# A change to a kernel

A Trainium2 kernel in Tile for eight cores. Each change is traced through the code before it is run; then its result is given, and at the end why.

## The inputs

From the reference program:

~~~python
kernel_name = 'mk_prb_d1_jaxref_r8_142960'
~~~

The reference program's inputs, by name, type and shape, before any split over the cores:

~~~text
L0_attn_x: bfloat16 [8, 1024, 128]
L0_attn_qkv_w: bfloat16 [128, 384]
L0_attn_qkv_b: bfloat16 [384]
L0_attn_gate_w: bfloat16 [128, 128]
L0_attn_gate_b: bfloat16 [128]
L0_attn_ln_g: bfloat16 [128]
L0_attn_ln_b: bfloat16 [128]
L0_ffn_router_w: bfloat16 [8, 128]
L0_ffn_router_b: bfloat16 [8]
L0_ffn_temperature: bfloat16 [1]
L0_ffn_wg: bfloat16 [8, 128, 256]
L0_ffn_wp: bfloat16 [8, 128, 256]
L0_ffn_wo: bfloat16 [8, 256, 128]
~~~

## The kernel

This version passes the check below.

~~~python
import math
from concourse import mybir
from concourse.libnrt import PhysicalAddress, get_dma_mask_from_physical, logical_to_physical_core_id
F32 = mybir.dt.float32
BF16 = mybir.dt.bfloat16
AF = mybir.ActivationFunctionType
ALU = mybir.AluOpType
AX = mybir.AxisListType
LN_EPS = 1e-5
DEN_EPS = 1e-6
GATE_EPS = 1e-8
def _core(arm, rank):
    logical = arm.logical - arm.logical % 8 + rank
    return PhysicalAddress.from_phys(logical_to_physical_core_id(logical, arm.node_id_4), node_id=arm.node_id_4)
def input_shard_spec():
    return {"L0_attn_x": (("core_a", "core_b", "hbm"), None, None)}
def kernel(tc, ins, outs):
    nc = tc.nc
    x_d = ins["L0_attn_x"]
    out = outs[0]
    T, D, E, FF, J = 1024, 128, 8, 256, 8
    with tc.sbuf_pool(name="const", bufs=1) as cp, tc.sbuf_pool(name="work", bufs=2) as wp, \
            tc.sbuf_pool(name="small", bufs=1) as sp, \
            tc.psum_pool(name="psm", bufs=6) as psm, tc.psum_pool(name="pso", bufs=1) as pso:
        def med(name, shape, dt=F32):
            return psm.tile(shape, dt, tag="m", name=name)
        def rtr(name, shape, dt=F32):
            return pso.tile(shape, dt, tag="o1", name=name)
        x_nat = cp.tile([128, J, D], BF16, name="x_nat")
        xs_src = x_d[0].rearrange("(c p i) d -> p c (i d)", p=128, i=2)
        xv = x_nat[:].rearrange("p (c i) d -> p c (i d)", i=2)
        vec = cp.tile([32, 128], BF16, name="vec")
        rbt = cp.tile([128, 16], BF16, name="rbt")
        wqkv = cp.tile([128, 512], BF16, name="wqkv")
        vec2 = cp.tile([32, 128], BF16, name="vec2")
        row = cp.tile([1, 256], BF16, name="row")
        qb = ins["L0_attn_qkv_b"]
        vlg = cp.tile([1, 128], BF16, name="vlg")
        wg = cp.tile([128, E, FF], BF16, name="wg")
        wgs = ins["L0_ffn_wg"].rearrange("e d f -> d e f")
        nc.sync.dma_start(out=xv[:, 0:2, :], in_=xs_src[:, 0:2, :])
        nc.sync.dma_start(out=vec[0:8, :], in_=ins["L0_ffn_router_w"][:, :])
        nc.sync.dma_start(out=xv[:, 2:4, :], in_=xs_src[:, 2:4, :])
        nc.sync.dma_start(out=rbt[:, 8:9], in_=ins["L0_ffn_temperature"][:].unsqueeze(0).to_broadcast([128, 1]))
        nc.sync.dma_start(out=vlg[:, :], in_=ins["L0_attn_ln_g"][:].unsqueeze(0))
        nc.sync.dma_start(out=wqkv[:, 0:384], in_=ins["L0_attn_qkv_w"][:, :])
        nc.sync.dma_start(out=wqkv[:, 384:512], in_=ins["L0_attn_gate_w"][:, :])
        nc.sync.dma_start(out=rbt[:, 0:8], in_=ins["L0_ffn_router_b"][:].unsqueeze(0).to_broadcast([128, 8]))
        nc.sync.dma_start(out=vec2[0:1, :], in_=ins["L0_attn_ln_b"][:].unsqueeze(0))
        nc.sync.dma_start(out=vec2[1:2, :], in_=ins["L0_attn_gate_b"][:].unsqueeze(0))
        nc.sync.dma_start(out=vec2[2:5, :], in_=qb.rearrange("(a d) -> a d", a=3))
        nc.sync.dma_start(out=row[0:1, :], in_=qb[128:384].unsqueeze(0))
        wpj = cp.tile([128, E, FF], BF16, name="wpj")
        wo = cp.tile([128, E, 2, D], BF16, name="wo")
        wps = ins["L0_ffn_wp"].rearrange("e d f -> d e f")
        wos = ins["L0_ffn_wo"].rearrange("e (c p) d -> p e c d", p=128)
        for dst, src in ((wg, wgs), (wpj, wps), (wo, wos)):
            for h in range(2):
                s = slice(4 * h, 4 * h + 4)
                nc.sync.dma_start(out=dst[:, s], in_=src[:, s])
        def smt(name, shape, dt=F32):
            return sp.tile(shape, dt, name=name)
        identf = cp.tile([128, 128], F32, name="identf")
        ident = cp.tile([128, 128], BF16, name="ident")
        warm = cp.tile([128, 512], BF16, name="warm")
        mask = cp.tile([128, 2, 2, 128], BF16, name="mask")
        ones = cp.tile([128, 512], BF16, name="ones")
        onesf = cp.tile([128, 128], F32, name="onesf")
        onesd = cp.tile([128, 128], BF16, name="onesd")
        vaug = cp.tile([128, J, D + 1], BF16, name="vaug")
        cst = cp.tile([128, 4], F32, name="cst")
        dmy = cp.tile([128, 1], F32, name="dmy")
        V, A, G, PE = nc.vector, nc.scalar, nc.gpsimd, nc.tensor
        H = [slice(0, 512), slice(512, 1024)]
        brow = smt("brow", [128, 256], BF16)
        def bj(a):
            return a.unsqueeze(2).to_broadcast([128, J, E])
        def be(a):
            return a.unsqueeze(1).to_broadcast([128, J, E])
        ET = mybir.EngineType
        order = tc.manual_schedule(engines={ET.PE, ET.Activation, ET.DVE, ET.Pool})
        order.__enter__()
        V.memset(ident[:], 1.0)
        G.affine_select(out=ident[:], in_=ident[:], compare_op=ALU.is_equal, fill=0.0, base=0,
                        pattern=[[-1, 128]], channel_multiplier=1)
        V.memset(warm[:], 0.0)
        V.memset(cst[:, 0:1], LN_EPS)
        V.memset(cst[:, 1:2], LN_EPS * LN_EPS)
        V.memset(cst[:, 2:3], math.log(2.0))
        A.activation(out=dmy[:], in_=cst[:, 0:1], func=AF.Sqrt)
        warm_ps = pso.tile([128, 512], F32, tag="o1", name="warm_ps")
        for _ in range(4):
            PE.matmul(out=warm_ps[:], lhsT=warm[:, 0:128], rhs=warm[:], start=True, stop=True)
        V.memset(onesd[:], 1.0 / D)
        V.memset(onesf[:], 1.0)
        V.memset(vaug[:, :, D:D + 1], 1.0)
        V.memset(ones[:], 1.0)
        G.memset(brow[:], 0.0)
        V.tensor_copy(out=identf[:], in_=ident[:])
        G.memset(mask[:], 1.0)
        G.affine_select(out=mask[:], in_=mask[:], compare_op=ALU.is_ge, fill=0.0, base=0,
                        pattern=[[0, 2], [0, 2], [1, 128]], channel_multiplier=-1)
        G.affine_select(out=mask[:, 1, 0, :], in_=mask[:, 1, 0, :], compare_op=ALU.is_ge, fill=0.0, base=-1,
                        pattern=[[1, 128]], channel_multiplier=-1)
        st = smt("st", [128, J, 6])
        xrT = cp.tile([128, J, 128], BF16, name="xrT")
        pv = rtr("pv", [128, 8], BF16)
        PE.transpose(out=pv[:], in_=vec[0:8, :], identity=ident[0:8, 0:8])
        mu, var, dm = smt("mu", [128, J]), smt("var", [128, J]), smt("dm", [128, J])
        rwT, itemp, wc = smt("rwT", [128, 8], BF16), smt("itemp", [128, 1]), smt("wc", [128, 8])
        w3, bT = smt("w3", [128, 24], BF16), smt("bT", [128, 8])
        raw_ps = {}
        def raw_t(h):
            pt = med("pt", [128, 4, 128], BF16)
            for jj in range(4):
                PE.transpose(out=pt[:, jj, :], in_=x_nat[:, 4 * h + jj, :], identity=ident[:])
            raw_ps[h] = pt
        def raw_t_copy(h):
            A.copy(out=xrT[:, 4 * h:4 * h + 4, :], in_=raw_ps[h][:])
        def bn(j):
            V.bn_stats(out=st[:, j, :], in_=x_nat[:, j, :])
        def warmup(n):
            wt = med("warm_t", [128, 512])
            for _ in range(n):
                PE.matmul(out=wt[:], lhsT=warm[:, 0:128], rhs=warm[:], start=True, stop=True)
        sqs, rstd, s2, ms2 = smt("sqs", [128, 2, J]), smt("rstd", [128, J]), smt("s2", [128, J]), smt("ms2", [128, J])
        xn2 = cp.tile([128, J, D], BF16, name="xn2")
        xnT = cp.tile([128, T], BF16, name="xnT")
        lngc, cols, lnb = smt("lngc", [128, 1]), smt("cols", [128, 8]), smt("lnb", [128, 1], BF16)
        wqs, pws = smt("wqs", [128, 512], BF16), smt("pws", [128, 8])
        HJ = [slice(0, 4), slice(4, 8)]
        def var1(h):
            V.tensor_tensor(out=dm[:, HJ[h]], in0=st[:, HJ[h], 1], in1=st[:, HJ[h], 4], op=ALU.subtract)
            V.tensor_tensor(out=var[:, HJ[h]], in0=st[:, HJ[h], 2], in1=st[:, HJ[h], 5], op=ALU.add)
        def var2(h):
            V.scalar_tensor_tensor(out=dm[:, HJ[h]], in0=dm[:, HJ[h]], scalar=0.25, in1=dm[:, HJ[h]],
                                   op0=ALU.mult, op1=ALU.mult)
        def var3(h):
            V.scalar_tensor_tensor(out=var[:, HJ[h]], in0=var[:, HJ[h]], scalar=1.0 / D, in1=dm[:, HJ[h]],
                                   op0=ALU.mult, op1=ALU.add)
        def sqrt2(h):
            A.activation(out=sqs[:, 1, HJ[h]], in_=var[:, HJ[h]], func=AF.Sqrt, bias=cst[:, 1:2], scale=1.0 + LN_EPS)
        def s2_step(h):
            V.reciprocal(out=s2[:, HJ[h]], in_=sqs[:, 1, HJ[h]])
        def mu_step(h):
            G.tensor_tensor(out=mu[:, HJ[h]], in0=st[:, HJ[h], 1], in1=st[:, HJ[h], 4], op=ALU.add)
        def ms2_step(h):
            V.scalar_tensor_tensor(out=ms2[:, HJ[h]], in0=mu[:, HJ[h]], scalar=-0.5, in1=s2[:, HJ[h]],
                                   op0=ALU.mult, op1=ALU.mult)
        def xn2_step(eng, j):
            eng.tensor_scalar(out=xn2[:, j, :], in0=x_nat[:, j, :], scalar1=s2[:, j:j + 1],
                              scalar2=ms2[:, j:j + 1], op0=ALU.mult, op1=ALU.add)
        def mm_xnT(h):
            pt = med("pt", [128, 512], BF16)
            for jj in range(4):
                PE.transpose(out=pt[:, jj * 128:(jj + 1) * 128], in_=xn2[:, 4 * h + jj, :], identity=ident[:])
            return pt
        bcol = smt("bcol", [128, 4])
        qT = cp.tile([128, T], BF16, name="qT")
        kT = cp.tile([128, T], BF16, name="kT")
        th = cp.tile([128, T], F32, name="th")
        kk = cp.tile([128, T], F32, name="kk")
        ek = cp.tile([128, T], F32, name="ek")
        eqx = cp.tile([128, T], F32, name="eqx")
        qpos = cp.tile([128, 512], F32, name="qpos")
        pgs, pks, pqs, pvs = {}, {}, {}, {}
        def mm_gate(h):
            pgs[h] = med("pg", [128, 512])
            PE.matmul(out=pgs[h][:], lhsT=wqs[:, 384:512], rhs=xnT[:, H[h]], start=True, stop=True)
        def mm_k(h):
            pks[h] = med("pk", [128, 512])
            PE.matmul(out=pks[h][:], lhsT=wqs[:, 128:256], rhs=xnT[:, H[h]], start=True, stop=False)
            PE.matmul(out=pks[h][:], lhsT=brow[:, 0:128], rhs=ones[:], start=False, stop=True)
        def mm_q(h):
            pqs[h] = pso.tile([128, 512], F32, tag="o0", name="pq1") if h else med("pq", [128, 512])
            PE.matmul(out=pqs[h][:], lhsT=wqs[:, 0:128], rhs=xnT[:, H[h]], start=True, stop=True)
        def mm_v(h):
            pvs[h] = med("pvv", [128, 4, 128])
            for jj in range(4):
                j = 4 * h + jj
                o = pvs[h][:, jj, :]
                PE.matmul(out=o, lhsT=xnT[:, j * 128:(j + 1) * 128], rhs=wqs[:, 256:384],
                          start=(jj == 0), stop=False, skip_group_check=True)
                PE.matmul(out=o, lhsT=ones[:, 0:128], rhs=brow[:, 128:256], start=False, stop=(jj == 3),
                          skip_group_check=True)
        def a_tanh(h):
            A.activation(out=th[:, H[h]], in_=pgs[h][:], func=AF.Tanh, scale=0.5, bias=bcol[:, 2:3])
        def v_kk(h):
            V.scalar_tensor_tensor(out=kk[:, H[h]], in0=th[:, H[h]], scalar=1.0, in1=pks[h][:],
                                   op0=ALU.add, op1=ALU.mult)
        def g_mk(h):
            G.tensor_scalar(out=ek[:, H[h]], in0=kk[:, H[h]], scalar1=0.0, scalar2=None, op0=ALU.min)
            G.tensor_scalar(out=kk[:, H[h]], in0=kk[:, H[h]], scalar1=0.0, scalar2=None, op0=ALU.max)
        def a_rk(h):
            A.activation(out=ek[:, H[h]], in_=kk[:, H[h]], func=AF.Relu, scale=-0.5)
        def a_ek(h):
            A.activation(out=ek[:, H[h]], in_=ek[:, H[h]], func=AF.Exp, scale=0.5 if h == 0 else -1.0,
                         bias=cst[:, 2:3])
        def v_kT(h):
            V.scalar_tensor_tensor(out=kT[:, H[h]], in0=kk[:, H[h]], scalar=2.0, in1=ek[:, H[h]],
                                   op0=ALU.add, op1=ALU.max)
        def g_pk(h):
            G.tensor_scalar(out=kk[:, H[h]], in0=kk[:, H[h]], scalar1=0.0, scalar2=None, op0=ALU.max)
        def g_kT(h):
            G.tensor_tensor(out=kT[:, H[h]], in0=kk[:, H[h]], in1=ek[:, H[h]], op=ALU.add)
        def a_rq(h):
            A.activation(out=eqx[:, H[h]], in_=pqs[h][:], func=AF.Relu, scale=-1.0, bias=bcol[:, 0:1])
        def a_eq(h):
            A.activation(out=eqx[:, H[h]], in_=eqx[:, H[h]], func=AF.Exp, scale=-1.0)
        def a_pq(h):
            A.activation(out=qpos[:], in_=pqs[h][:], func=AF.Relu, bias=bcol[:, 3:4])
        def g_qT(h):
            G.tensor_tensor(out=qT[:, H[h]], in0=qpos[:], in1=eqx[:, H[h]], op=ALU.add)
        def v_qT(h):
            V.scalar_tensor_tensor(out=qT[:, H[h]], in0=pqs[h][:], scalar=bcol[:, 1:2], in1=eqx[:, H[h]],
                                   op0=ALU.add, op1=ALU.max)
        def a_v(h):
            A.copy(out=vaug[:, 4 * h:4 * h + 4, 0:D], in_=pvs[h][:])
        rg = cp.tile([128, 2, E, 2, 512], BF16, name="rg")
        pgm = {}
        def mm_g(b, k):
            pgm[b, k] = med("pgm", [128, 512])
            PE.matmul(out=pgm[b, k][:], lhsT=wg[:, k // 2, (k % 2) * 128:(k % 2 + 1) * 128],
                      rhs=xnT[:, H[b]], start=True, stop=True)
        def a_g(b, k):
            A.activation(out=rg[:, b, k // 2, k % 2, :], in_=pgm[b, k][:], func=AF.Relu)
        gq = [(b, k) for b in range(2) for k in range(2 * E)]
        gpos = [0, 0]
        def gm(n):
            for _ in range(n):
                if gpos[0] < len(gq):
                    mm_g(*gq[gpos[0]])
                    gpos[0] += 1
        def ga(n):
            for _ in range(n):
                if gpos[1] < gpos[0]:
                    a_g(*gq[gpos[1]])
                    gpos[1] += 1
        def pje(a):
            return a.rearrange("p j e -> p (j e)")
        def pej(a):
            return a.rearrange("p j e -> p e j")
        raw_t(0)
        A.copy(out=rwT[:], in_=pv[:])
        pw = rtr("pw", [128, 8])
        PE.matmul(out=pw[:], lhsT=onesd[:], rhs=rwT[:], start=True, stop=True)
        A.copy(out=pws[:], in_=pw[:])
        raw_t_copy(0)
        raw_t(1)
        warmup(3)
        for j in range(4):
            bn(j)
        var1(0)
        bn(4)
        var2(0)
        mu_step(0)
        bn(5)
        var3(0)
        sqrt2(0)
        raw_t_copy(1)
        G.tensor_tensor(out=wc[:], in0=rwT[:], in1=pws[:], op=ALU.subtract)
        G.tensor_copy(out=w3[:, 0:8], in_=wc[:])
        G.tensor_tensor(out=wc[:], in0=wc[:], in1=w3[:, 0:8], op=ALU.subtract)
        G.tensor_copy(out=w3[:, 8:16], in_=wc[:])
        G.tensor_tensor(out=w3[:, 16:24], in0=wc[:], in1=w3[:, 8:16], op=ALU.subtract)
        V.tensor_scalar(out=itemp[:], in0=rbt[:, 8:9], scalar1=0.1, scalar2=None, op0=ALU.max)
        bn(6)
        V.reciprocal(out=itemp[:], in_=itemp[:])
        bn(7)
        s2_step(0)
        var1(1)
        ms2_step(0)
        var2(1)
        mu_step(1)
        var3(1)
        xn2_step(V, 1)
        xn2_step(G, 2)
        A.activation(out=xn2[:, 0, :], in_=x_nat[:, 0, :], func=AF.Identity, scale=s2[:, 0:1], bias=ms2[:, 0:1])
        sqrt2(1)
        A.activation(out=sqs[:, 0, :], in_=var[:], func=AF.Sqrt, bias=cst[:, 0:1])
        xn2_step(V, 3)
        pr = pso.tile([128, J, 24], F32, tag="o0", name="pr")
        for j in range(J):
            PE.matmul(out=pr[:, j, :], lhsT=xrT[:, j, :], rhs=w3[:], start=(j == 0), stop=(j == J - 1),
                      skip_group_check=True)
        warmup(3)
        plg = med("plg", [128, 1], BF16)
        PE.transpose(out=plg[:], in_=vlg[0:1, :], identity=ident[0:1, 0:1])
        G.tensor_scalar(out=bT[:], in0=rbt[:, 0:8], scalar1=itemp[:], scalar2=None, op0=ALU.mult)
        A.activation(out=dmy[:], in_=sqs[:, 1, 0:1], func=AF.Exp, scale=0.0)
        px0 = mm_xnT(0)
        prs, sc, rm = smt("prs", [128, J, E]), smt("sc", [128, J, E]), smt("rm", [128, J])
        rsT = smt("rsT", [128, J])
        V.tensor_reduce(out=prs[:], in_=pr[:].rearrange("p j (s e) -> p j e s", s=3), axis=AX.X, op=ALU.add)
        s2_step(1)
        V.reciprocal(out=rstd[:], in_=sqs[:, 0, :])
        ms2_step(1)
        V.tensor_scalar(out=rsT[:], in0=rstd[:], scalar1=itemp[:], scalar2=None, op0=ALU.mult)
        for j in (6, 7):
            xn2_step(G, j)
        V.tensor_tensor(out=sc[:], in0=prs[:], in1=bj(rsT[:]), op=ALU.mult)
        pb = med("pb", [128, 8], BF16)
        PE.transpose(out=pb[:, 0:5], in_=vec2[0:5, :], identity=ident[0:5, 0:5])
        V.tensor_copy(out=lnb[:], in_=pb[:, 0:1])
        V.tensor_copy(out=cols[:, 0:5], in_=pb[:, 0:5])
        pbias = med("pbias", [128, 2])
        PE.matmul(out=pbias[:, 0:1], lhsT=wqkv[:, 0:128], rhs=lnb[:], start=True, stop=False, skip_group_check=True)
        PE.matmul(out=pbias[:, 1:2], lhsT=wqkv[:, 384:512], rhs=lnb[:], start=False, stop=True, skip_group_check=True)
        pbr = pso.tile([1, 256], F32, tag="o0", name="pbr")
        PE.matmul(out=pbr[:], lhsT=lnb[:], rhs=wqkv[:, 128:384], start=True, stop=False)
        PE.matmul(out=pbr[:], lhsT=ones[0:1, 0:1], rhs=row[0:1, :], start=False, stop=True)
        A.copy(out=brow[0:1, :], in_=pbr[:])
        V.tensor_tensor(out=sc[:], in0=sc[:], in1=be(bT[:]), op=ALU.add)
        V.tensor_copy(out=xnT[:, H[0]], in_=px0[:])
        V.tensor_reduce(out=rm[:], in_=sc[:], axis=AX.X, op=ALU.max)
        V.tensor_copy(out=lngc[:], in_=plg[:])
        xn2_step(V, 4)
        warmup(1)
        V.tensor_tensor(out=sc[:], in0=sc[:], in1=bj(rm[:]), op=ALU.subtract)
        xn2_step(V, 5)
        V.tensor_scalar(out=wqs[:], in0=wqkv[:], scalar1=lngc[:], scalar2=None, op0=ALU.mult)
        gm(2)
        pst = rtr("pst", [64, 128])
        PE.transpose(out=pst[:], in_=pje(sc[:]), identity=identf[:])
        px1 = mm_xnT(1)
        mm_gate(0)
        Ex = smt("Ex", [128, J, E])
        m64, cm = smt("m64", [64, 1]), smt("cm", [128, E])
        ga(1)
        A.activation(out=Ex[:], in_=sc[:], func=AF.Exp)
        A.copy(out=xnT[:, H[1]], in_=px1[:])
        V.tensor_reduce(out=m64[:], in_=pst[:], axis=AX.X, op=ALU.max)
        V.tensor_tensor(out=bcol[:, 2:3], in0=pbias[:, 1:2], in1=cols[:, 1:2], op=ALU.add)
        V.tensor_scalar(out=bcol[:, 2:3], in0=bcol[:, 2:3], scalar1=0.5, scalar2=None, op0=ALU.mult)
        V.scalar_tensor_tensor(out=bcol[:, 0:1], in0=pbias[:, 0:1], scalar=-1.0, in1=cols[:, 2:3],
                               op0=ALU.mult, op1=ALU.subtract)
        qf, mr, rs1 = smt("qf", [128, J]), smt("mr", [128, J]), smt("rs1", [128, J])
        base = cp.tile([128, J, D], F32, name="base")
        G.tensor_tensor(out=qf[:], in0=rstd[:], in1=rstd[:], op=ALU.mult)
        G.tensor_tensor(out=mr[:], in0=mu[:], in1=rstd[:], op=ALU.mult)
        G.tensor_scalar(out=rs1[:], in0=rstd[:], scalar1=1.0, scalar2=None, op0=ALU.add)
        G.tensor_tensor(out=qf[:], in0=qf[:], in1=var[:], op=ALU.mult)
        G.tensor_scalar(out=mr[:], in0=mr[:], scalar1=-0.5, scalar2=None, op0=ALU.mult)
        G.tensor_scalar(out=qf[:], in0=qf[:], scalar1=LN_EPS, scalar2=None, op0=ALU.add)
        def g_base0(js):
            for j in js:
                G.tensor_scalar(out=base[:, j, :], in0=x_nat[:, j, :], scalar1=rs1[:, j:j + 1],
                                scalar2=mr[:, j:j + 1], op0=ALU.mult, op1=ALU.add)
        r, rsum, c = smt("r", [128, J]), smt("rsum", [128, J]), smt("c", [128, E])
        K, Q, PP = (smt(n, [128, J, E]) for n in ("K", "Q", "PP"))
        rs, eq, srt = smt("rs", [128, J]), smt("eq", [128, J, E]), smt("srt", [128, J, 8])
        def colsum():
            pc = rtr("pc", [128, J, E])
            PE.matmul(out=pje(pc[:]), lhsT=onesf[:], rhs=pje(PP[:]), start=True, stop=True)
            return pc
        def colnorm(pc):
            V.tensor_reduce(out=c[:], in_=pej(pc[:]), axis=AX.X, op=ALU.add)
            V.reciprocal(out=c[:], in_=c[:])
            V.tensor_tensor(out=Q[:], in0=PP[:], in1=be(c[:]), op=ALU.mult)
        def rownorm():
            V.tensor_reduce(out=rsum[:], in_=Q[:], axis=AX.X, op=ALU.add)
            V.reciprocal(out=r[:], in_=rsum[:])
            V.tensor_tensor(out=PP[:], in0=Q[:], in1=bj(r[:]), op=ALU.mult)
        a_tanh(0)
        pmb = rtr("pmb", [128, J, E])
        PE.matmul(out=pje(pmb[:]), lhsT=m64[:].to_broadcast([64, 128]), rhs=identf[0:64, 0:64], start=True, stop=True)
        gm(1)
        mm_gate(1)
        mm_k(0)
        mm_q(0)
        V.tensor_reduce(out=rsum[:], in_=Ex[:], axis=AX.X, op=ALU.add)
        V.reciprocal(out=r[:], in_=rsum[:])
        V.tensor_scalar(out=bcol[:, 1:2], in0=bcol[:, 0:1], scalar1=-1.0, scalar2=1.0, op0=ALU.mult, op1=ALU.add)
        V.tensor_scalar(out=bcol[:, 3:4], in0=bcol[:, 0:1], scalar1=-1.0, scalar2=None, op0=ALU.mult)
        V.tensor_reduce(out=cm[:], in_=pej(pmb[:]), axis=AX.X, op=ALU.max)
        V.tensor_tensor(out=sc[:], in0=sc[:], in1=be(cm[:]), op=ALU.subtract)
        A.activation(out=K[:], in_=sc[:], func=AF.Exp)
        a_tanh(1)
        ga(1)
        a_rq(0)
        a_eq(0)
        ga(1)
        V.tensor_tensor(out=PP[:], in0=K[:], in1=bj(r[:]), op=ALU.mult)
        pc = colsum()
        v_kk(0)
        g_mk(0)
        gm(1)
        mm_k(1)
        gm(1)
        warmup(1)
        ga(1)
        colnorm(pc)
        rownorm()
        pc = colsum()
        v_kk(1)
        mm_q(1)
        gm(2)
        a_ek(0)
        g_kT(0)
        ga(1)
        a_rk(1)
        a_ek(1)
        ga(2)
        colnorm(pc)
        gm(2)
        rownorm()
        pc = colsum()
        g_pk(1)
        v_qT(0)
        k_nat = cp.tile([128, 6, D], BF16, name="k_nat")
        mm_v(0)
        ga(2)
        mm_v(1)
        gm(1)
        def mm_knat(js):
            ptk = med("ptk", [128, len(js), 128], BF16)
            for n_, j in enumerate(js):
                PE.transpose(out=ptk[:, n_, :], in_=kT[:, j * 128:(j + 1) * 128], identity=ident[:])
            A.copy(out=k_nat[:, js[0]:js[-1] + 1, :], in_=ptk[:])
        ATm = cp.tile([128, 4, 2, 2, 128], BF16, name="ATm")
        att = cp.tile([128, 4, 2, D], F32, name="att")
        pas = {}
        def mm_a(ch):
            pas[ch] = rtr("pa", [128, 2, 256])
            for i in range(2):
                j = 2 * ch + i
                PE.matmul(out=pas[ch][:, i, :], lhsT=kT[:, j * 128:(j + 1) * 128],
                          rhs=qT[:, ch * 256:(ch + 1) * 256], start=(i == 0), stop=(i == 1), skip_group_check=True)
        def v_mask(ch):
            V.tensor_tensor(out=ATm[:, ch].rearrange("p a b t -> p (a b t)"),
                            in0=pas[ch][:].rearrange("p a t -> p (a t)"),
                            in1=mask[:].rearrange("p a b t -> p (a b t)"), op=ALU.mult)
        a_v(0)
        a_v(1)
        mm_knat(range(4))
        colnorm(pc)
        Qq = smt("Qq", [128, J, E])
        G.tensor_tensor(out=Qq[:], in0=Q[:], in1=bj(qf[:]), op=ALU.mult)
        g_kT(1)
        mm_a(0)
        gm(1)
        V.tensor_reduce(out=rs[:], in_=Q[:], axis=AX.X, op=ALU.add)
        for j in range(J):
            V.max(out=srt[:, j, :], in_=Q[:, j, :])
        V.tensor_scalar(out=srt[:, :, 2], in0=rs[:], scalar1=GATE_EPS, scalar2=GATE_EPS, op0=ALU.add, op1=ALU.mult)
        V.tensor_tensor(out=eq[:], in0=Q[:], in1=srt[:, :, 1:2].to_broadcast([128, J, E]), op=ALU.is_ge)
        V.tensor_reduce(out=rs[:], in_=srt[:, :, 0:3], axis=AX.X, op=ALU.add)
        V.tensor_tensor(out=eq[:], in0=Qq[:], in1=eq[:], op=ALU.mult)
        V.reciprocal(out=rs[:], in_=rs[:])
        wgt = smt("wgt", [128, J, E], BF16)
        V.tensor_tensor(out=wgt[:], in0=eq[:], in1=bj(rs[:]), op=ALU.mult)
        wT8 = smt("wT8", [8, T], BF16)
        xg = cp.tile([128, 2, E, 512], BF16, name="xg")
        def w_rows(h):
            pw8 = med("pw8", [8, 512], BF16)
            for jj in range(4):
                PE.transpose(out=pw8[:, jj * 128:(jj + 1) * 128], in_=wgt[:, 4 * h + jj, :], identity=ident[:])
            A.copy(out=wT8[:, H[h]], in_=pw8[:])
        def x_first(e):
            pgb = med("pgb", [128, 512], BF16)
            for j in range(4):
                PE.transpose(out=pgb[:, j * 128:(j + 1) * 128], in_=wgt[:, j, e:e + 1].to_broadcast([128, 128]),
                             identity=ident[:])
            V.tensor_tensor(out=xg[:, 0, e, :], in0=pgb[:], in1=xnT[:, H[0]], op=ALU.mult)
        x_first(0)
        w_rows(0)
        x_first(1)
        x_first(2)
        Gb = cp.tile([128, E, T], BF16, name="Gb")
        every = cp.tile([128, 8, T], BF16, name="every")
        mine2 = cp.tile([128, T], BF16, name="mine")
        mine = mine2[:].rearrange("p (b f) -> p b f", b=2)
        rden = smt("rden", [128, 4, 2])
        po = {}
        po[0] = pso.tile([128, 4, D], F32, tag="o0", name="po0")
        hs, pps, phs, pns = {}, {}, {}, {}
        def via_act(b, k):
            return k % 4 == 3 if b == 0 else k % 2 == 1
        def x_vec(b, e):
            V.tensor_tensor(out=xg[:, b, e, :], in0=xnT[:, H[b]], in1=Gb[:, e, H[b]], op=ALU.mult)
        def x_dma(b, e):
            nc.sync.dma_start(out=Gb[:, e, H[b]],
                              in_=wT8[e:e + 1, H[b]].unsqueeze(1).to_broadcast([1, 128, 512]))
        def x_pool(b, e):
            G.tensor_tensor(out=xg[:, b, e, :], in0=xnT[:, H[b]], in1=Gb[:, e, H[b]], op=ALU.mult)
        def mm_p(b, k):
            pps[b, k] = med("pp", [128, 512])
            PE.matmul(out=pps[b, k][:], lhsT=wpj[:, k // 2, (k % 2) * 128:(k % 2 + 1) * 128], rhs=xg[:, b, k // 2, :],
                      start=True, stop=True)
            if via_act(b, k):
                phs[b, k] = wp.tile([128, 512], BF16, tag="ph", bufs=4, name="ph")
                A.copy(out=phs[b, k][:], in_=pps[b, k][:])
        def h_mul(b, k):
            hs[b, k] = wp.tile([128, 512], BF16, tag="h", bufs=6, name="h")
            src = phs[b, k] if via_act(b, k) else pps[b, k]
            V.tensor_tensor(out=hs[b, k][:], in0=src[:], in1=rg[:, b, k // 2, k % 2, :], op=ALU.mult)
        def mm_o(b, k):
            for jj in range(4):
                PE.matmul(out=po[b][:, jj, :], lhsT=hs[b, k][:, jj * 128:(jj + 1) * 128],
                          rhs=wo[:, k // 2, k % 2, :], start=(k == 0 and jj == 0),
                          stop=(k == 2 * E - 1 and jj == 3), skip_group_check=True)
        def fin(b):
            V.tensor_tensor(out=mine[:, b, :].rearrange("p (j d) -> p j d", j=4), in0=po[b][:],
                            in1=base[:, 4 * b:4 * b + 4, :], op=ALU.add)
        def mm_n(ch):
            pns[ch] = (med if ch % 2 else rtr)("pn", [128, 2, D + 1])
            for i in range(2):
                j = 2 * ch + i
                for ip in range(2):
                    PE.matmul(out=pns[ch][:, i, :], lhsT=ATm[:, ch, ip, i, :], rhs=vaug[:, 2 * ch + ip, :],
                              start=(ip == 0 and i == 0), stop=False, skip_group_check=True)
                if ch:
                    PE.matmul(out=pns[ch][:, i, :], lhsT=qT[:, j * 128:(j + 1) * 128], rhs=S[:, ch - 1, :],
                              start=False, stop=False, skip_group_check=True)
        def v_den(ch):
            V.tensor_scalar(out=rden[:, ch, :], in0=pns[ch][:, :, D], scalar1=2.0 * DEN_EPS, scalar2=None, op0=ALU.add)
        def v_rec(ch):
            V.reciprocal(out=rden[:, ch, :], in_=rden[:, ch, :])
        def v_att(ch):
            V.tensor_tensor(out=att[:, ch], in0=pns[ch][:, :, 0:D],
                            in1=rden[:, ch, :].unsqueeze(2).to_broadcast([128, 2, D]), op=ALU.mult)
        def g_base(ch):
            bs = base[:, 2 * ch:2 * ch + 2, :]
            G.tensor_tensor(out=bs, in0=bs, in1=att[:, ch], op=ALU.add)
        for e in range(3, E):
            x_dma(0, e)
        g_base0(range(8))
        for e in range(3, E):
            x_pool(0, e)
        S = cp.tile([128, 3, D + 1], BF16, name="S")
        pS = med("pS", [128, D + 1])
        def s_step(ch):
            for i in range(2):
                j = 2 * ch + i
                PE.matmul(out=pS[:], lhsT=k_nat[:, j, :], rhs=vaug[:, j, :], start=(j == 0), stop=(j == 5),
                          skip_group_check=True)
            A.copy(out=S[:, ch, :], in_=pS[:])
        mm_p(0, 0)
        mm_p(0, 1)
        a_rq(1)
        a_eq(1)
        ga(1)
        mm_p(0, 2)
        N = 2 * E
        O_AT = {1: [0], 2: [1], 3: []}
        A_AT = {4: 1, 5: 2, 7: 3}
        M_AT = {3: 0, 5: 1, 6: 2, 8: 3}
        N_AT = {9: 0, 10: 1, 12: 2, 14: 3}
        for k in range(N + 2):
            if k + 3 < N:
                mm_p(0, k + 3)
            if k < N:
                gm(1)
            if k - 2 in N_AT:
                v_den(N_AT[k - 2])
            if k < N:
                h_mul(0, k)
                ga(2 if k == 2 else 1)
            if k == 1:
                v_qT(1)
            if k == 4:
                w_rows(1)
                for e in range(E):
                    x_dma(1, e)
                mm_knat(range(4, 6))
            if k in M_AT:
                v_mask(M_AT[k])
            if k - 2 in N_AT:
                v_rec(N_AT[k - 2])
            if k - 3 in N_AT:
                v_att(N_AT[k - 3])
                g_base(N_AT[k - 3])
            if k in (5, 7, 9, 11, 13, 15):
                x_pool(1, (k - 5) // 2)
            if k in (4, 5, 6):
                s_step(k - 4)
            for ko in O_AT.get(k, [k - 2] if k > 3 else []):
                mm_o(0, ko)
            if k in A_AT:
                mm_a(A_AT[k])
            if k in N_AT:
                mm_n(N_AT[k])
        for e in range(6, E):
            x_pool(1, e)
        def xa2(s_, e):
            return 0 < e < E - 1 if s_ else e % 2 == 1
        def mm_p2(s_, e):
            w = slice(s_ * 256, s_ * 256 + 256)
            pps[s_, e] = med("pp", [128, 2, 256])
            for f in range(2):
                PE.matmul(out=pps[s_, e][:, f, :], lhsT=wpj[:, e, f * 128:(f + 1) * 128], rhs=xg[:, 1, e, w],
                          start=(f == 0), stop=(f == 1), skip_group_check=True)
            if xa2(s_, e):
                phs[s_, e] = wp.tile([128, 2, 256], BF16, tag="ph", bufs=4, name="ph")
                A.copy(out=phs[s_, e][:], in_=pps[s_, e][:])
        def h_mul2(s_, e):
            hs[s_, e] = wp.tile([128, 2, 256], BF16, tag="h", bufs=6, name="h")
            src = phs[s_, e] if xa2(s_, e) else pps[s_, e]
            for f in ([slice(0, 1), slice(1, 2)] if (s_, e) == (1, E - 1) else [slice(0, 2)]):
                V.tensor_tensor(out=hs[s_, e][:, f], in0=src[:, f], in1=rg[:, 1, e, f, s_ * 256:s_ * 256 + 256],
                                op=ALU.mult)
        def mm_o2(s_, e):
            for f in range(2):
                for jj in range(2):
                    PE.matmul(out=po2[s_][:, jj, :], lhsT=hs[s_, e][:, f, jj * 128:(jj + 1) * 128],
                              rhs=wo[:, e, f, :], start=(e == 0 and f == 0 and jj == 0),
                              stop=(e == E - 1 and f == 1 and jj == 1), skip_group_check=True)
        def fin2(s_):
            V.tensor_tensor(out=mine[:, 1, s_ * 256:s_ * 256 + 256].rearrange("p (j d) -> p j d", j=2),
                            in0=po2[s_][:], in1=base[:, 4 + 2 * s_:6 + 2 * s_, :], op=ALU.add)
        po2 = {0: pso.tile([128, 2, D], F32, tag="o1", name="po1")}
        seq = [(s_, e) for s_ in range(2) for e in range(E)]
        for i in range(3):
            mm_p2(*seq[i])
        for i in range(len(seq) + 1):
            if i + 3 < len(seq):
                mm_p2(*seq[i + 3])
            gm(2)
            if i < len(seq):
                h_mul2(*seq[i])
            ga(2)
            if i >= 1:
                mm_o2(*seq[i - 1])
            if i == 2:
                fin(0)
                po2[1] = pso.tile([128, 2, D], F32, tag="o0", name="po2")
            if i == E:
                fin2(0)
        fin2(1)
        order.__exit__(None, None, None)
        pieces = [(0, 512), (512, 768), (768, 1024)]
        with tc.collective(replica_groups=[list(range(8))], shared_outs=[every[:]], sems=3) as cc_:
            for arm in tc.SwitchCoreId([ET.Pool, ET.SP], n=128):
                rank = arm.logical % 8
                root = _core(arm, 0)
                masks = [get_dma_mask_from_physical(_core(arm, r_).phys, root.phys) for r_ in range(8)]
                total = sum(bin(m_).count("1") for m_ in masks[1:])
                if rank:
                    for n_, (lo, hi) in enumerate(pieces):
                        cc_.remote_dma(every[:, rank, lo:hi], mine2[:, lo:hi], remote_sem=cc_.sems[n_], pid=root.pnc,
                                       routing_id=root.rid, dma_engine_mask=masks[rank])
                else:
                    cc_.wait_entry_barrier(synchronizes=[every[:]])
                    for n_, (lo, hi) in enumerate(pieces):
                        def rows(a, b_):
                            return out[a:b_, lo:hi, :].rearrange("r (c p i) d -> p r c (i d)", p=128, i=2)
                        c_ = (hi - lo) // 256
                        nc.sync.dma_start(out=rows(0, 1)[:, 0], in_=mine2[:, lo:hi].rearrange("p (c f) -> p c f", c=c_))
                        cc_.wait_inc(cc_.sems[n_], total, acquire=[every[:, :, lo:hi]])
                        if c_ == 1:
                            for a, b_ in ((1, 4), (4, 8)):
                                nc.sync.dma_start(out=rows(a, b_)[:, :, 0, :], in_=every[:, a:b_, lo:hi])
                        else:
                            for rr in range(1, 8):
                                nc.sync.dma_start(out=rows(rr, rr + 1)[:, 0],
                                                  in_=every[:, rr, lo:hi].rearrange("p (c f) -> p c f", c=c_))
~~~

## The check

Each version is built for the chip and then run in the instruction-level simulator with its race detector on. The run must end, and the outputs must be finite and agree with the reference within bounds. A version can fail by a data race, a semaphore race, a deadlock, NaN or inf, wrong values, a read of memory that it has not written, or a refusal by the build. The simulator fills memory that was never written with NaN and refuses most reads of bytes that still belong to an earlier tile. Tile gives a tile its slot at its first write; tiles of one tag take their slots in the order in which the code first writes them, while other ready work may be reordered; a deadlock over slots is found when the kernel is built.

## Change 1, to the kernel above

~~~diff
--- before.py
+++ after.py
@@ -36,8 +36,6 @@
         row = cp.tile([1, 256], BF16, name="row")
         qb = ins["L0_attn_qkv_b"]
         vlg = cp.tile([1, 128], BF16, name="vlg")
-        wg = cp.tile([128, E, FF], BF16, name="wg")
-        wgs = ins["L0_ffn_wg"].rearrange("e d f -> d e f")
         nc.sync.dma_start(out=xv[:, 0:2, :], in_=xs_src[:, 0:2, :])
         nc.sync.dma_start(out=vec[0:8, :], in_=ins["L0_ffn_router_w"][:, :])
         nc.sync.dma_start(out=xv[:, 2:4, :], in_=xs_src[:, 2:4, :])
@@ -50,14 +48,16 @@
         nc.sync.dma_start(out=vec2[1:2, :], in_=ins["L0_attn_gate_b"][:].unsqueeze(0))
         nc.sync.dma_start(out=vec2[2:5, :], in_=qb.rearrange("(a d) -> a d", a=3))
         nc.sync.dma_start(out=row[0:1, :], in_=qb[128:384].unsqueeze(0))
-        wpj = cp.tile([128, E, FF], BF16, name="wpj")
-        wo = cp.tile([128, E, 2, D], BF16, name="wo")
-        wps = ins["L0_ffn_wp"].rearrange("e d f -> d e f")
-        wos = ins["L0_ffn_wo"].rearrange("e (c p) d -> p e c d", p=128)
-        for dst, src in ((wg, wgs), (wpj, wps), (wo, wos)):
-            for h in range(2):
-                s = slice(4 * h, 4 * h + 4)
-                nc.sync.dma_start(out=dst[:, s], in_=src[:, s])
+        wgp = cp.tile([128, 2, 4, 2 * FF], BF16, name="wgp")
+        wos = cp.tile([128, 4, 4, D], BF16, name="wos")
+        for dst, src, n in ((wgp[:, :, :, 0:FF], "L0_ffn_wg", 2), (wgp[:, :, :, FF:2 * FF], "L0_ffn_wp", 2),
+                            (wos[:], "L0_ffn_wo", 4)):
+            for b in range(2):
+                for eh in range(2):
+                    p0 = 32 * (2 * b + eh)
+                    sv = ins[src][4 * eh:4 * eh + 4].rearrange("r (s b g) f -> b g s r f", s=n, b=2)
+                    for s_ in range(n):
+                        nc.sync.dma_start(out=dst[p0:p0 + 32, s_], in_=sv[b][:, s_])
         def smt(name, shape, dt=F32):
             return sp.tile(shape, dt, name=name)
         identf = cp.tile([128, 128], F32, name="identf")
@@ -102,6 +102,17 @@
                         pattern=[[0, 2], [0, 2], [1, 128]], channel_multiplier=-1)
         G.affine_select(out=mask[:, 1, 0, :], in_=mask[:, 1, 0, :], compare_op=ALU.is_ge, fill=0.0, base=-1,
                         pattern=[[1, 128]], channel_multiplier=-1)
+        xz = cp.tile([128, 2, T], BF16, name="xz")
+        G.memset(xz[64:128, 0, :], 0.0)
+        G.memset(xz[0:64, 1, :], 0.0)
+        pat = smt("pat", [128, 32], BF16)
+        G.memset(pat[:], 0.0)
+        for i in range(4):
+            G.affine_select(out=pat[:], in_=pat[:], compare_op=ALU.not_equal, fill=float(16 ** i), base=127 - i,
+                            pattern=[[-4, 32]], channel_multiplier=-1)
+        bsel = smt("bsel", [128, 1])
+        for g_ in range(4):
+            G.memset(bsel[32 * g_:32 * g_ + 32, :], 8.0 * 4369.0 * (g_ % 2))
         st = smt("st", [128, J, 6])
         xrT = cp.tile([128, J, 128], BF16, name="xrT")
         pv = rtr("pv", [128, 8], BF16)
@@ -216,26 +227,10 @@
                                    op0=ALU.add, op1=ALU.max)
         def a_v(h):
             A.copy(out=vaug[:, 4 * h:4 * h + 4, 0:D], in_=pvs[h][:])
-        rg = cp.tile([128, 2, E, 2, 512], BF16, name="rg")
-        pgm = {}
-        def mm_g(b, k):
-            pgm[b, k] = med("pgm", [128, 512])
-            PE.matmul(out=pgm[b, k][:], lhsT=wg[:, k // 2, (k % 2) * 128:(k % 2 + 1) * 128],
-                      rhs=xnT[:, H[b]], start=True, stop=True)
-        def a_g(b, k):
-            A.activation(out=rg[:, b, k // 2, k % 2, :], in_=pgm[b, k][:], func=AF.Relu)
-        gq = [(b, k) for b in range(2) for k in range(2 * E)]
-        gpos = [0, 0]
         def gm(n):
-            for _ in range(n):
-                if gpos[0] < len(gq):
-                    mm_g(*gq[gpos[0]])
-                    gpos[0] += 1
+            warmup(n)
         def ga(n):
-            for _ in range(n):
-                if gpos[1] < gpos[0]:
-                    a_g(*gq[gpos[1]])
-                    gpos[1] += 1
+            pass
         def pje(a):
             return a.rearrange("p j e -> p (j e)")
         def pej(a):
@@ -334,6 +329,9 @@
         V.tensor_scalar(out=bcol[:, 2:3], in0=bcol[:, 2:3], scalar1=0.5, scalar2=None, op0=ALU.mult)
         V.scalar_tensor_tensor(out=bcol[:, 0:1], in0=pbias[:, 0:1], scalar=-1.0, in1=cols[:, 2:3],
                                op0=ALU.mult, op1=ALU.subtract)
+        for h in range(2):
+            for s_ in range(2):
+                nc.sync.dma_start(out=xz[64 * s_:64 * s_ + 64, s_, H[h]], in_=xnT[64 * s_:64 * s_ + 64, H[h]])
         qf, mr, rs1 = smt("qf", [128, J]), smt("mr", [128, J]), smt("rs1", [128, J])
         base = cp.tile([128, J, D], F32, name="base")
         G.tensor_tensor(out=qf[:], in0=rstd[:], in1=rstd[:], op=ALU.mult)
@@ -434,76 +432,74 @@
         a_v(1)
         mm_knat(range(4))
         colnorm(pc)
-        Qq = smt("Qq", [128, J, E])
-        G.tensor_tensor(out=Qq[:], in0=Q[:], in1=bj(qf[:]), op=ALU.mult)
         g_kT(1)
         mm_a(0)
         gm(1)
+        U16 = mybir.dt.uint16
+        idx, idb = smt("idx", [128, J, 8], U16), smt("idb", [128, J, 2], BF16)
+        wgt = smt("wgt", [128, J, 2])
+        tags = cp.tile([128, J, 3, 32], U16, name="tags")
         V.tensor_reduce(out=rs[:], in_=Q[:], axis=AX.X, op=ALU.add)
         for j in range(J):
             V.max(out=srt[:, j, :], in_=Q[:, j, :])
+        for j in range(J):
+            V.max_index(out=idx[:, j, :], in_max=srt[:, j, :], in_values=Q[:, j, :])
+        def tag_set(js):
+            pt = med("ptag", [128, len(js), 3, 32])
+            V.tensor_copy(out=idb[:, js[0]:js[-1] + 1, :], in_=idx[:, js[0]:js[-1] + 1, 0:2])
+            for n_, j in enumerate(js):
+                for o_, c_, lo, hi in ((0, 0, 0, 128), (1, 1, 0, 128), (2, 0, 0, 64), (2, 1, 64, 128)):
+                    PE.matmul(out=pt[lo:hi, n_, o_, :], lhsT=idb[:, j, c_:c_ + 1].to_broadcast([128, hi - lo]), rhs=pat[:],
+                              start=(n_ == 0 and o_ == 0), stop=(n_ == len(js) - 1 and hi == 128 and o_ == 2),
+                              skip_group_check=True)
+            V.tensor_scalar(out=tags[:, js[0]:js[-1] + 1].rearrange("p a b c -> p (a b c)"),
+                            in0=pt[:].rearrange("p a b c -> p (a b c)"), scalar1=bsel[:], scalar2=None, op0=ALU.add)
+        tag_set(range(2))
         V.tensor_scalar(out=srt[:, :, 2], in0=rs[:], scalar1=GATE_EPS, scalar2=GATE_EPS, op0=ALU.add, op1=ALU.mult)
-        V.tensor_tensor(out=eq[:], in0=Q[:], in1=srt[:, :, 1:2].to_broadcast([128, J, E]), op=ALU.is_ge)
         V.tensor_reduce(out=rs[:], in_=srt[:, :, 0:3], axis=AX.X, op=ALU.add)
-        V.tensor_tensor(out=eq[:], in0=Qq[:], in1=eq[:], op=ALU.mult)
         V.reciprocal(out=rs[:], in_=rs[:])
-        wgt = smt("wgt", [128, J, E], BF16)
-        V.tensor_tensor(out=wgt[:], in0=eq[:], in1=bj(rs[:]), op=ALU.mult)
-        wT8 = smt("wT8", [8, T], BF16)
-        xg = cp.tile([128, 2, E, 512], BF16, name="xg")
-        def w_rows(h):
-            pw8 = med("pw8", [8, 512], BF16)
-            for jj in range(4):
-                PE.transpose(out=pw8[:, jj * 128:(jj + 1) * 128], in_=wgt[:, 4 * h + jj, :], identity=ident[:])
-            A.copy(out=wT8[:, H[h]], in_=pw8[:])
-        def x_first(e):
-            pgb = med("pgb", [128, 512], BF16)
-            for j in range(4):
-                PE.transpose(out=pgb[:, j * 128:(j + 1) * 128], in_=wgt[:, j, e:e + 1].to_broadcast([128, 128]),
-                             identity=ident[:])
-            V.tensor_tensor(out=xg[:, 0, e, :], in0=pgb[:], in1=xnT[:, H[0]], op=ALU.mult)
-        x_first(0)
-        w_rows(0)
-        x_first(1)
-        x_first(2)
-        Gb = cp.tile([128, E, T], BF16, name="Gb")
+        V.tensor_tensor(out=rs[:], in0=rs[:], in1=qf[:], op=ALU.mult)
+        V.tensor_tensor(out=wgt[:], in0=srt[:, :, 0:2], in1=rs[:].unsqueeze(2).to_broadcast([128, J, 2]), op=ALU.mult)
+        tag_set(range(2, 5))
+        tag_set(range(5, J))
         every = cp.tile([128, 8, T], BF16, name="every")
         mine2 = cp.tile([128, T], BF16, name="mine")
         mine = mine2[:].rearrange("p (b f) -> p b f", b=2)
         rden = smt("rden", [128, 4, 2])
         po = {}
         po[0] = pso.tile([128, 4, D], F32, tag="o0", name="po0")
-        hs, pps, phs, pns = {}, {}, {}, {}
-        def via_act(b, k):
-            return k % 4 == 3 if b == 0 else k % 2 == 1
-        def x_vec(b, e):
-            V.tensor_tensor(out=xg[:, b, e, :], in0=xnT[:, H[b]], in1=Gb[:, e, H[b]], op=ALU.mult)
-        def x_dma(b, e):
-            nc.sync.dma_start(out=Gb[:, e, H[b]],
-                              in_=wT8[e:e + 1, H[b]].unsqueeze(1).to_broadcast([1, 128, 512]))
-        def x_pool(b, e):
-            G.tensor_tensor(out=xg[:, b, e, :], in0=xnT[:, H[b]], in1=Gb[:, e, H[b]], op=ALU.mult)
-        def mm_p(b, k):
-            pps[b, k] = med("pp", [128, 512])
-            PE.matmul(out=pps[b, k][:], lhsT=wpj[:, k // 2, (k % 2) * 128:(k % 2 + 1) * 128], rhs=xg[:, b, k // 2, :],
-                      start=True, stop=True)
-            if via_act(b, k):
-                phs[b, k] = wp.tile([128, 512], BF16, tag="ph", bufs=4, name="ph")
-                A.copy(out=phs[b, k][:], in_=pps[b, k][:])
-        def h_mul(b, k):
-            hs[b, k] = wp.tile([128, 512], BF16, tag="h", bufs=6, name="h")
-            src = phs[b, k] if via_act(b, k) else pps[b, k]
-            V.tensor_tensor(out=hs[b, k][:], in0=src[:], in1=rg[:, b, k // 2, k % 2, :], op=ALU.mult)
-        def mm_o(b, k):
-            for jj in range(4):
-                PE.matmul(out=po[b][:, jj, :], lhsT=hs[b, k][:, jj * 128:(jj + 1) * 128],
-                          rhs=wo[:, k // 2, k % 2, :], start=(k == 0 and jj == 0),
-                          stop=(k == 2 * E - 1 and jj == 3), skip_group_check=True)
+        pns = {}
+        pgp, hT = {}, {}
+        rg = {}
+        def mm_gp(j):
+            for c_ in range(2):
+                pgp[j, c_] = med("pgp", [128, 2 * FF])
+                for s_ in range(2):
+                    PE.matmul_sparse(out=pgp[j, c_][:], lhsT=xz[:, s_, j * 128:(j + 1) * 128], tags=tags[:, j, c_, :],
+                                     rhs=wgp[:, s_], start=(s_ == 0), stop=(s_ == 1))
+        def h_mul(j):
+            rg[j] = wp.tile([128, 4, 2, 64], BF16, tag="h", bufs=3, name="h")
+            for c_ in range(2):
+                t = wp.tile([128, FF], BF16, tag="rg", bufs=4, name="rg")
+                A.activation(out=t[:], in_=pgp[j, c_][:, 0:FF], func=AF.Relu, scale=wgt[:, j, c_:c_ + 1])
+                V.tensor_tensor(out=rg[j][:, :, c_, :], in0=pgp[j, c_][:, FF:2 * FF].rearrange("p (s f) -> p s f", s=4),
+                                in1=t[:].rearrange("p (s f) -> p s f", s=4), op=ALU.mult)
+        def mm_t(j):
+            ph = med("ph", [128, 4, 128], BF16)
+            for s_ in range(4):
+                PE.transpose(out=ph[:, s_, :], in_=rg[j][:, s_].rearrange("p c f -> p (c f)"), identity=ident[:])
+            hT[j] = wp.tile([128, 4, 128], BF16, tag="hT", bufs=3, name="hT")
+            A.copy(out=hT[j][:], in_=ph[:])
+        def mm_o(j):
+            b, jj = (0, j) if j < 4 else (1 + (j - 4) // 2, j % 2)
+            for s_ in range(4):
+                PE.matmul_sparse(out=po[b][:, jj, :], lhsT=hT[j][:, s_, :], tags=tags[:, j, 2, :], rhs=wos[:, s_],
+                                 start=(s_ == 0), stop=(s_ == 3))
         def fin(b):
             V.tensor_tensor(out=mine[:, b, :].rearrange("p (j d) -> p j d", j=4), in0=po[b][:],
                             in1=base[:, 4 * b:4 * b + 4, :], op=ALU.add)
         def mm_n(ch):
-            pns[ch] = (med if ch % 2 else rtr)("pn", [128, 2, D + 1])
+            pns[ch] = med("pn", [128, 2, D + 1])
             for i in range(2):
                 j = 2 * ch + i
                 for ip in range(2):
@@ -522,11 +518,7 @@
         def g_base(ch):
             bs = base[:, 2 * ch:2 * ch + 2, :]
             G.tensor_tensor(out=bs, in0=bs, in1=att[:, ch], op=ALU.add)
-        for e in range(3, E):
-            x_dma(0, e)
         g_base0(range(8))
-        for e in range(3, E):
-            x_pool(0, e)
         S = cp.tile([128, 3, D + 1], BF16, name="S")
         pS = med("pS", [128, D + 1])
         def s_step(ch):
@@ -535,97 +527,44 @@
                 PE.matmul(out=pS[:], lhsT=k_nat[:, j, :], rhs=vaug[:, j, :], start=(j == 0), stop=(j == 5),
                           skip_group_check=True)
             A.copy(out=S[:, ch, :], in_=pS[:])
-        mm_p(0, 0)
-        mm_p(0, 1)
         a_rq(1)
         a_eq(1)
-        ga(1)
-        mm_p(0, 2)
-        N = 2 * E
-        O_AT = {1: [0], 2: [1], 3: []}
-        A_AT = {4: 1, 5: 2, 7: 3}
-        M_AT = {3: 0, 5: 1, 6: 2, 8: 3}
-        N_AT = {9: 0, 10: 1, 12: 2, 14: 3}
-        for k in range(N + 2):
-            if k + 3 < N:
-                mm_p(0, k + 3)
-            if k < N:
-                gm(1)
-            if k - 2 in N_AT:
-                v_den(N_AT[k - 2])
-            if k < N:
-                h_mul(0, k)
-                ga(2 if k == 2 else 1)
-            if k == 1:
-                v_qT(1)
-            if k == 4:
-                w_rows(1)
-                for e in range(E):
-                    x_dma(1, e)
-                mm_knat(range(4, 6))
-            if k in M_AT:
-                v_mask(M_AT[k])
-            if k - 2 in N_AT:
-                v_rec(N_AT[k - 2])
-            if k - 3 in N_AT:
-                v_att(N_AT[k - 3])
-                g_base(N_AT[k - 3])
-            if k in (5, 7, 9, 11, 13, 15):
-                x_pool(1, (k - 5) // 2)
-            if k in (4, 5, 6):
-                s_step(k - 4)
-            for ko in O_AT.get(k, [k - 2] if k > 3 else []):
-                mm_o(0, ko)
-            if k in A_AT:
-                mm_a(A_AT[k])
-            if k in N_AT:
-                mm_n(N_AT[k])
-        for e in range(6, E):
-            x_pool(1, e)
-        def xa2(s_, e):
-            return 0 < e < E - 1 if s_ else e % 2 == 1
-        def mm_p2(s_, e):
-            w = slice(s_ * 256, s_ * 256 + 256)
-            pps[s_, e] = med("pp", [128, 2, 256])
-            for f in range(2):
-                PE.matmul(out=pps[s_, e][:, f, :], lhsT=wpj[:, e, f * 128:(f + 1) * 128], rhs=xg[:, 1, e, w],
-                          start=(f == 0), stop=(f == 1), skip_group_check=True)
-            if xa2(s_, e):
-                phs[s_, e] = wp.tile([128, 2, 256], BF16, tag="ph", bufs=4, name="ph")
-                A.copy(out=phs[s_, e][:], in_=pps[s_, e][:])
-        def h_mul2(s_, e):
-            hs[s_, e] = wp.tile([128, 2, 256], BF16, tag="h", bufs=6, name="h")
-            src = phs[s_, e] if xa2(s_, e) else pps[s_, e]
-            for f in ([slice(0, 1), slice(1, 2)] if (s_, e) == (1, E - 1) else [slice(0, 2)]):
-                V.tensor_tensor(out=hs[s_, e][:, f], in0=src[:, f], in1=rg[:, 1, e, f, s_ * 256:s_ * 256 + 256],
-                                op=ALU.mult)
-        def mm_o2(s_, e):
-            for f in range(2):
-                for jj in range(2):
-                    PE.matmul(out=po2[s_][:, jj, :], lhsT=hs[s_, e][:, f, jj * 128:(jj + 1) * 128],
-                              rhs=wo[:, e, f, :], start=(e == 0 and f == 0 and jj == 0),
-                              stop=(e == E - 1 and f == 1 and jj == 1), skip_group_check=True)
+        v_qT(1)
         def fin2(s_):
             V.tensor_tensor(out=mine[:, 1, s_ * 256:s_ * 256 + 256].rearrange("p (j d) -> p j d", j=2),
-                            in0=po2[s_][:], in1=base[:, 4 + 2 * s_:6 + 2 * s_, :], op=ALU.add)
-        po2 = {0: pso.tile([128, 2, D], F32, tag="o1", name="po1")}
-        seq = [(s_, e) for s_ in range(2) for e in range(E)]
-        for i in range(3):
-            mm_p2(*seq[i])
-        for i in range(len(seq) + 1):
-            if i + 3 < len(seq):
-                mm_p2(*seq[i + 3])
-            gm(2)
-            if i < len(seq):
-                h_mul2(*seq[i])
-            ga(2)
-            if i >= 1:
-                mm_o2(*seq[i - 1])
-            if i == 2:
+                            in0=po[1 + s_][:], in1=base[:, 4 + 2 * s_:6 + 2 * s_, :], op=ALU.add)
+        def attend(ch):
+            v_den(ch)
+            v_rec(ch)
+            v_att(ch)
+            g_base(ch)
+        for i in range(J + 2):
+            if i < J:
+                mm_gp(i)
+                h_mul(i)
+            if i < 4:
+                v_mask(i)
+            if i < 3:
+                mm_a(i + 1)
+            if i == 1:
+                mm_knat(range(4, 6))
+            if 1 <= i <= 3:
+                s_step(i - 1)
+            if 2 <= i <= 5:
+                mm_n(i - 2)
+            if 3 <= i <= 6:
+                attend(i - 3)
+            if i == 6:
+                po[1] = pso.tile([128, 2, D], F32, tag="o1", name="po1")
+            if 1 <= i <= J:
+                mm_t(i - 1)
+            if i >= 2:
+                mm_o(i - 2)
+            if i == 5:
                 fin(0)
-                po2[1] = pso.tile([128, 2, D], F32, tag="o0", name="po2")
-            if i == E:
+            if i == 7:
                 fin2(0)
+                po[2] = pso.tile([128, 2, D], F32, tag="o0", name="po2")
         fin2(1)
         order.__exit__(None, None, None)
         pieces = [(0, 512), (512, 768), (768, 1024)]
~~~

### Trace

1. Hunks in order.
 - Loads: `wg`, `wpj`, `wo` become `wgp` [128,2,4,512] and `wos` [128,4,4,128], filled in 32-partition blocks.
 - Setup: new `xz` [128,2,1024], `pat` [128,32], `bsel` [128,1], all written first on Pool.
 - `gm` becomes `warmup(n)` on PSUM tag "m"; `ga` becomes empty; the relu buffer `rg` goes.
 - Four sync DMAs copy `xnT` into `xz`.
 - Gating: `max_index`, `idx`, `idb`, `tags`, `tag_set`; `wgt` becomes [128,J,2] fp32; `xg`, `Gb`, `wT8` go.
 - Experts: `mm_gp`, `h_mul`, `mm_t`, `mm_o` on tags "m", "h", "rg", "hT"; `pn` always takes tag "m".
 - Main loop: ten trips; `po[1]` on "o1", `po[2]` on "o0".

2. Weight coverage. `p0 = 32 * (2 * b + eh)` gives 0, 32, 64, 96. For wg, `"r (s b g) f -> b g s r f"` with s=2, b=2 leaves g=32, since 2·2·32=128; `sv[b][:, s_]` is [32,4,256] and matches `dst[p0:p0+32, s_]`. For wo, s=4 leaves g=32 over 256 rows and gives [32,4,128]. Columns 0:256 and 256:512 of `wgp` come from wg and wp. Every byte of both tiles is written.

3. Does `xz` hold unwritten bytes when `mm_gp` reads all 128 partitions? Plane 0 has partitions 64:128 zeroed and 0:64 from the DMA; plane 1 the reverse. Both halves H[0], H[1] are copied, and the DMA lines stand after both writes of `xnT`. The memsets and DMAs do not overlap. Covered, and ordered as tile accesses.

4. Tag arithmetic. `pat` is filled where 127−i−p−4n=0, so pat[127−4n−i, n]=16^i. With `idb` as a broadcast stationary operand, every output row m holds the sum over i of 16^i·idx[127−4n−i]: 128 tokens packed four to a word. The largest is 7·4369=30583; `bsel` adds 34952 on groups g_=1,3, and the total is 65535, which fits uint16. 4096 and the indices 0 to 7 are exact in bf16. No rounding or overflow.

5. Does the nibble name the correct weights? Its value is 8b+e, with b the parity of the 32-row group. The weights sit in block 2b+eh at slot r, with e=4eh+r, so 8b+e=4·(2b+eh)+r: block and slot read as one 16-way choice. For `mm_gp`, row 64s+32b+g of `xz` carries feature 64s+32b+g, and `wgp[:, s_]` holds that feature at block 2b+eh, row g. For `mm_o`, `hT` row 64c+32b+g carries choice c and hidden feature 64s+32b+g; the third tag set gives rows 0:64 index 0 and rows 64:128 index 1. Both uses agree on one layout. The Trainium skill does not say how the sparse matmul decodes tags, nor why tokens run in reverse; the lines are consistent among themselves.

6. PSUM groups in `tag_set`. Only `n_ == 0 and o_ == 0` starts, over all 128 partitions. Later outputs use disjoint columns, or partition halves 0:64 and 64:128 in different quadrants, so bits are clear and they overwrite, as the PSUM page of the Trainium skill states. The largest tile is 3·3·32=288 fp32, under 512. In `mm_o` each jj starts a group after the previous one has stopped; a start clears bits, not data, so finished columns survive.

7. `srt[:, :, 2]` is overwritten after the eight `V.max_index` calls in DVE's code order, so the indices come from intact maxima. The weight is srt·qf/(top two + eps term), the same quantity as before. `relu(w·g)·p` equals `relu(g)·(w·p)` as w is positive: Q is a normalised exponential and qf is positive.

8. Operands: `matmul_sparse` output [128,512] fp32 is one bank; `mm_o` output is 128 columns. Pool touches no PSUM. ACT takes `wgt` as a [128,1] fp32 scale. `tags` is written to SBUF, so the 4-byte PSUM write rule does not apply. ACT and DVE read the same `pgp` bank, but DVE needs `t`, which that ACT instruction wrote, so it follows.

9. Can tag "m", six slots, deadlock? `pS` is first written at trip 1 and last read after `s_step(2)` in trip 3. Trip 0: two `pgp`. Trip 1: two `pgp`, `ptk`, `pS`, `ph`; trip 0's pair is freed by `h_mul(0)`, which needs nothing later. Trip 2: two `pgp`, `pn0`, `ph1`. Trip 3 starts with `pS` and `pn0` held, as `attend(0)` follows `h_mul(3)`; the two `pgp` make four, `pn1` five, `ph2` six. Everything older is freed by ACT or DVE work issued earlier. Strict rotation would set trip 3's first `pgp`, the sixth tile after `pS`, on `pS`'s slot; the allocator page describes a free pool, so a different free slot serves. Later trips hold fewer.

10. Tag "o1": pa1 to pa3 each follow the previous `v_mask` in the code; `po[1]` is first written at trip 6, after `v_mask(3)` at trip 3. Tag "o0": `pq1` is last read by `v_qT(1)` before the loop; `po0` runs trips 2 to 5, `fin(0)` at 5, and `po[2]` is first written at trip 8. "h" and "hT" have three slots and are consumed one trip after writing; "rg" has four, consumed at once.

11. Loop order: `mm_n(1)` at trip 3 needs S[0] from trip 1; `mm_n(3)` at trip 5 needs S[2] from trip 3. `s_step(2)` needs `k_nat` 4 and 5 from trip 1. `fin(0)` at 5 follows attend(1) at 4; `fin2(0)` at 7 follows `mm_o(5)` at 7 and attend(2) at 5; the last `mm_o(7)` is at trip 9, before `fin2(1)`. Each read has its producer earlier.

12. Removed work: `ga` and `gm` took tiles that only the old expert path read. `warmup` tiles have no reader and free at once. `eq` stays unwritten and unread. Space falls by over 50 KiB: rg 32, xg 16, Gb 16 go, against `xz` 4 and `tags` 1.5.

13. Weighing: no race, slot cycle, unwritten read or index fault appears. The riskiest new access is the sparse matmul's read through `tags`; it closes by the line `G.memset(bsel[32 * g_:32 * g_ + 32, :], 8.0 * 4369.0 * (g_ % 2))`, whose values match the block order of the loads. What remains is undocumented decode (wrong values) and slot rotation around `pS` (deadlock). The forecast is a pass.

Verdict before the run: it passes the check (chance of passing: 75 in 100).

### Result

The version passed the check.

## Why change 1 passed

A near version deadlocked:

~~~text
concourse.bass_interp.DeadlockException: Deadlock detected!
Tile pn_662 (needed by I-663, InstMatmult from kernel.py::506) is waiting for a slot of tag 'o1' of pool 'pso' (bufs=1); all of that tag's slots are held by pa_656.
If the tiles on a line above must be live at the same time, raise bufs= for their tag or give some of them another tag.
Core 0, ins I-664, InstMatmult from kernel.py::506 deadlocked waiting for instruction I-663, InstMatmult from kernel.py::506 to start in instruction I-664
Core 0, ins I-665, InstMatmult from kernel.py::506 deadlocked waiting for instruction I-664, InstMatmult from kernel.py::506 to start in instruction I-665
[cut]
~~~

From that version to this one:

~~~diff
--- before.py
+++ after.py
@@ -500,5 +500,5 @@
                             in1=base[:, 4 * b:4 * b + 4, :], op=ALU.add)
         def mm_n(ch):
-            pns[ch] = (med if ch % 2 else rtr)("pn", [128, 2, D + 1])
+            pns[ch] = med("pn", [128, 2, D + 1])
             for i in range(2):
                 j = 2 * ch + i
~~~

The likeliest place to break is tag "o1" of `pso`, which has `bufs=1`. In the new loop, trip 2 runs `v_mask(2)`, then `mm_a(3)`, which puts the fourth `pa` in that slot, then `mm_n(0)`. Only `v_mask(3)`, in trip 3, frees that `pa`.

The line that keeps it right is `pns[ch] = med("pn", [128, 2, D + 1])`: `pn` takes one of the six slots of tag "m" and never asks for "o1".

The near version wrote `(med if ch % 2 else rtr)`, so `mm_n(0)` asked for "o1". Its message says `pn_662` waits for a slot of 'o1' held by `pa_656`. In code order only `mm_n(0)` has a `pa` as the "o1" tile before its `pn`, so these are the tiles of `mm_n(0)` and `mm_a(3)`. The cycle, from the code: `manual_schedule` lists PE and DVE. On DVE `v_mask(3)` stands behind `h_mul(3)`, which reads the `pgp` that `mm_gp(3)` writes, and on PE `mm_gp(3)` stands behind the blocked `mm_n(0)`.

The rule, from the message and the code: a one-slot tag must be freed by work that does not depend on the instruction waiting for it. The kernel before the change kept the `rtr` choice safely, because `M_AT` places `v_mask(3)` at k=8 and `N_AT` places `mm_n(0)` at k=9.

The trace in hindsight. The forecast was right. Steps 9 and 10 decided it: step 9 counts `pn0` and `pn1` under tag "m", and step 10 then leaves "o1" to the `pa` tiles and `po[1]`. The trace never shows that an "o1" `pn` would collide with `mm_a(3)`, and step 13 names the tags decode as the riskiest access instead.

Step 5 rested on an unstated decode of `matmul_sparse`, and step 9 on a free pool of slots. The pass settles both: in the simulator the values agree with the reference, and at the build the tiles around `pS` do not block. A run on a chip is not run.

To carry over. When a loop is reordered around a one-slot PSUM tag, list the tag's tiles in the new code order. For each next first write, check that the read freeing the previous tile does not sit behind work that needs the blocked instruction.
